# A change to a kernel

A Trainium2 kernel in Tile. Each change is traced through the code before it is run; then its result is given, and at the end why.

## The inputs

From the reference program:

~~~python
kernel_name = 'mk_gnn_ffn_d1_gnn_r8_61dbb5'
~~~

The reference program's inputs, by name, type and shape:

~~~text
x: float32 [1250, 512]
src: int32 [41250]
dst: int32 [41250]
L0_gnn_W1: float32 [128, 512]
L0_gnn_b1: float32 [128]
L0_gnn_W2: float32 [64, 128]
L0_gnn_b2: float32 [64]
L0_gnn_Wd1: float32 [128, 64]
L0_gnn_bd1: float32 [128]
L0_gnn_Wd2: float32 [256, 128]
L0_gnn_bd2: float32 [256]
L0_gnn_Wd3: float32 [512, 256]
L0_gnn_bd3: float32 [512]
L0_ffn_expert_weights: float32 [512, 2]
L0_ffn_expert_indices: int32 [512, 2]
L0_ffn_w1: float32 [8, 512, 256]
L0_ffn_w2: float32 [8, 256, 512]
~~~

## The kernel

This version passes the check below. Parts that the changes do not touch are left out, as marked.

~~~python
from contextlib import ExitStack
import concourse.bass as bass
import concourse.tile as tile
from concourse import mybir
from concourse.masks import make_identity
from concourse._compat import with_exitstack
F32 = mybir.dt.float32
F16 = mybir.dt.float16
BF16 = mybir.dt.bfloat16
U16 = mybir.dt.uint16
I32 = mybir.dt.int32
AF = mybir.ActivationFunctionType
OP = mybir.AluOpType
P = 128
LN_EPS = 1e-5
def kernel_body(tc, *args):
    nc = tc.nc
    with tc.tile_pool(name="flag", bufs=1) as pool:
        flag = pool.tile([1, 1], I32, name="flag")
        sorted_path(tc, flag, *args)
        missed = nc.values_load(flag[0:1, 0:1], min_val=0, max_val=1)
        with tc.If(missed == 1):
            general_path(tc, *args)
GN = 6
SL = 256
WIN = 896
GB = 8
# ... lines 28 to 35 stand in the diff
    tc: tile.TileContext,
    flag: bass.AP,
    x: bass.AP,
    src: bass.AP,
    dst: bass.AP,
    W1T: bass.AP,
# ... lines 42 to 50 left out
    ew: bass.AP,
    ei: bass.AP,
    w1: bass.AP,
    w2: bass.AP,
    out: bass.AP,
):
    nc = tc.nc
    N, D = x.shape
    E = src.shape[0]
    HID = W1T.shape[1]
    LAT = W2T.shape[1]
    D1 = Wd1T.shape[1]
    D2 = Wd2T.shape[1]
    NT = (N + P - 1) // P
    KD = D // P
    K2 = D2 // P
    TOK, TOPK = ew.shape
    TT = TOK // P
    NE, _, FF = w1.shape
    KF = FF // P
    assert HID == P and D1 == P and D == 512 and TOK == 512 and 2 * LAT == P
    NG = (N + GN - 1) // GN
    LASTG = (NG - 1) // SG * SG
    CG = (NG + 1) // 2
# ... lines 75 to 81 stand in the diff
    chunks = [(c, min(512, N - c)) for c in range(0, N, 512)]
# ... lines 83 to 92 stand in the diff
    wring = ctx.enter_context(tc.tile_pool(name="wring", bufs=WAHEAD))
    work = ctx.enter_context(tc.tile_pool(name="work", bufs=2))
    dram = ctx.enter_context(tc.tile_pool(name="dram", bufs=1, space=bass.MemoryType.DRAM))
    held = ctx.enter_context(tc.tile_pool(name="held", bufs=len(chunks), space=bass.MemoryType.PSUM))
    graph_only = ctx.enter_context(ExitStack())
    graph = graph_only.enter_context(tc.tile_pool(name="graph", bufs=1))
    ohp = graph_only.enter_context(tc.tile_pool(name="ohp", bufs=3))
    accs = graph_only.enter_context(tc.tile_pool(name="accs", bufs=2, space=bass.MemoryType.PSUM))
    mixed = graph_only.enter_context(tc.tile_pool(name="mixed", bufs=3, space=bass.MemoryType.PSUM))
    def held_bank(name):
        return held.tile([P, 512], F32, tag="held", name=name)
    def bank(name):
        return mixed.tile([P, 512], F32, tag="mixed", name=name)
    slope = (GN * E) // N
    half = WIN // 2
    last = E - WIN
    win = graph.tile([CG, 2, WIN], I32)
    rest = []
    for c in range(2):
# ... lines 112 to 114 left out
        cuts = sorted({0, lo, hi, inner[-1] + 1, CG})
        for a, b in zip(cuts[:-1], cuts[1:]):
            step = starts[a + 1] - starts[a] if b - a > 1 else 0
            assert all(starts[p] == starts[a] + step * (p - a) for p in range(a, b))
            piece = (
                win[a:b, c, :],
                bass.AP(tensor=dst.tensor, offset=dst.offset + starts[a], ap=[[step, b - a], [1, WIN]]),
# ... lines 122 to 124 left out
            else:
                rest.append(piece)
    for to, of in rest:
        nc.scalar.dma_start(out=to, in_=of)
    xs = big.tile([P, NT, D], F32)
    W1s = const.tile([P, KD, HID], F32)
    SOON = 5
    def load_x(t, q):
        q.dma_start(out=xs[: rows(t), t, :], in_=x[t * P : t * P + rows(t)])
    for t in range(SOON):
# ... lines 135 to 140 stand in the diff
    )
    iota_m = const.tile([P, P], F16)
    nc.gpsimd.iota(
        iota_m, pattern=[[1, P]], base=0, channel_multiplier=0, allow_small_or_imprecise_dtypes=True
    )
    iota_n = const.tile([P, GN, NT], F16)
    nc.gpsimd.iota(
        iota_n,
        pattern=[[TW, GN], [1, NT]],
# ... lines 150 to 157 left out
    nc.vector.tensor_scalar(node0, gi, float(GN), None, op0=OP.mult)
    first = const.tile([CG, 2], F32)
    nc.vector.tensor_scalar(first, gi, float(slope), float(half), op0=OP.mult, op1=OP.subtract)
    nc.vector.tensor_scalar(first, first, 0.0, float(last), op0=OP.max, op1=OP.min)
    lead = const.tile([CG, 2, 2], F32)
    nc.vector.tensor_scalar(lead[:, 0, :], gi, -float(GN), None, op0=OP.mult)
    nc.vector.tensor_scalar(lead[:, 1, :], gi, -float(GN * TW), None, op0=OP.mult)
# ... lines 165 to 168 left out
    eps = const.tile([P, 1], F32)
    nc.vector.memset(eps, LN_EPS)
    warm = const.tile([P, 1], F32)
    nc.scalar.activation(warm, eps, AF.Sqrt)
# ... lines 173 to 181 left out
    h2 = graph.tile([P, NT, LAT], F32)
    if NF < NT:
        edge = rows(NF) // 32 * 32
# ... lines 185 to 190 left out
    lates = [graph.tile([P, SG, NK], F16, name=f"on1_{i}") for i in range(3)]
    for late in lates:
        nc.vector.memset(late, 0.0)
    iota_d = graph.tile([P, 2, HT * CG, GN], F16)
    for c in range(2):
        nc.vector.tensor_copy(
            iota_d[:, c], iota_m[:, :GN].unsqueeze(1).broadcast_to([P, HT * CG, GN])
        )
    nc.vector.memset(iota_d[:, 0, CG:, :LATE], -1.0)
    nc.vector.memset(iota_d[:, 1, CG:LASTG, :LATE], -1.0)
    less = const.tile([CG, 2], F32)
    begin = const.tile([CG, 2], I32)
    sg = graph.tile([CG, 2, SL], I32)
    dg = graph.tile([CG, 2, SL], I32)
    winh = win.bitcast(U16).rearrange("p c (w two) -> p c w two", two=2)
    for c in range(2):
        junk = graph.tile([CG, WIN], F16, tag="junk", name=f"junk{c}")
        nc.vector.tensor_scalar(
# ... lines 209 to 213 left out
            op1=OP.add,
            accum_out=less[:, c : c + 1],
        )
        nc.vector.tensor_scalar(
            begin[:, c : c + 1],
            less[:, c : c + 1],
            first[:, c : c + 1],
            float(E - SL),
            op0=OP.add,
            op1=OP.min,
        )
        for a, to in ((dst, dg), (src, sg)):
            nc.gpsimd.indirect_dma_start(
                out=to[:, c, :],
                out_offset=None,
                in_=a.rearrange("(o e) -> o e", o=1),
                in_offset=bass.IndirectOffsetOnAxis(ap=begin[:, c : c + 1], axis=1),
            )
    PER = 512 // HID
    products = [held_bank(f"ph{j}") for j in range((NT + PER - 1) // PER)]
    def statistics(t):
        r = rows(t)
# ... lines 236 to 240 left out
    def center(t):
        r = rows(t)
        centered[t] = work.tile([P, D], F32, tag="xc", name=f"xc{t}")
# ... lines 244 to 246 left out
    def turned(t):
        r = rows(t)
# ... lines 249 to 251 left out
        pt = bank(f"pt{t}").rearrange("p (k r) -> p k r", k=KD)
        for k in range(KD):
            nc.tensor.transpose(pt[:, k, :r], xc[:r, k * P : (k + 1) * P], ident[:r, :r])
        xTs[t] = work.tile([P, KD, P], F32, tag="xT", name=f"xT{t}")
        nc.scalar.copy(xTs[t][:, :, :r], pt[:, :, :r])
    def product(t):
        r = rows(t)
        xT = xTs.pop(t)
        to = products[t // PER][:r, (t % PER) * HID : (t % PER + 1) * HID]
        for k in range(KD):
            nc.tensor.matmul(to, xT[:, k, :r], W1s[:, k, :], start=(k == 0), stop=(k == KD - 1))
# ... lines 263 to 265 left out
    def keys(c):
# ... lines 267 to 271 left out
        nc.scalar.activation(
            scaled, dg[:, c, :], AF.Identity, bias=lead[:, 1, c : c + 1], scale=float(TW)
# ... lines 274 to 290 left out
    def turn_keys(c, key_m, key_n, key_d):
        for key, to, name, copy in (
            (key_m, keys_m, "m", nc.scalar.copy),
            (key_n, keys_n, "n", nc.scalar.copy if c else nc.vector.tensor_copy),
            (key_d, keys_d, "d", nc.scalar.copy),
        ):
# ... lines 297 to 306 left out
            if name == "d":
                copy(to[:, c], view.unsqueeze(2).broadcast_to([P, HT * CG, 2]))
            else:
                view = view.rearrange("p (h g) -> p g h", h=HT)
                copy(to[:, c * CG : (c + 1) * CG], view.unsqueeze(3).broadcast_to([P, CG, HT, 4]))
    line = dram.tile([NT * P], F32, name="line")
    drow = big.tile([P, N], F32)
    rrow = win.rearrange("p c w -> p (c w)").bitcast(F32)[0:1, :N]
    ohd = graph.tile([P, HT, 2 * CG, GN], F16)
    def degree_rows(c):
        nc.vector.tensor_tensor(
# ... lines 318 to 321 left out
            .unsqueeze(3)
            .broadcast_to([P, HT, CG, GN // 2, 2]),
            op=OP.is_equal,
        )
    nodes = ohd.rearrange("p h g i -> p h (g i)")
    def degree_sums():
        pd = bank("pd")
        for t in range(NT):
            r = rows(t)
# ... lines 331 to 338 left out
        for r, ts in ((P, slice(0, NF)), (rows(NT - 1), slice(NF, NT))):
            nc.scalar.activation(root[:r, ts], pd[:r, ts], AF.Sqrt, bias=ones[:r])
        for r, ts in ((P, slice(0, NF)), (rows(NT - 1), slice(NF, NT))):
            nc.scalar.copy(deg[:r, ts], pd[:r, ts])
    def degree_row():
        for c, w in chunks:
            pr = bank(f"pr{c}")
# ... lines 346 to 350 left out
    def degree_inverse():
# ... lines 352 to 354 left out
        nc.sync.dma_start(
            out=drow, in_=bass.AP(tensor=line.tensor, offset=line.offset, ap=[[0, P], [1, N]])
# ... lines 357 to 359 left out
    def cut(h, parts, name):
        r, n = h.shape[0], h.free_size()
        low = work.tile([P, 512], F32, tag="low32", name=f"low{name}")[:r, :n]
        low = low.rearrange("p (a b) -> p a b", b=h.shape[2])
        nc.scalar.copy(parts[0], h)
        def middle():
            nc.vector.tensor_sub(low, h, parts[0])
            nc.scalar.copy(parts[1], low)
            cuts.append((slot[0], lambda: nc.vector.tensor_sub(parts[2], low, parts[1])))
        cuts.append((slot[0], middle))
    def cut_on():
        ready = [c for c in cuts if c[0] < slot[0]][:2]
        for c in ready:
# ... lines 373 to 379 left out
    def deviations(a, b):
        nc.scalar.activation(sd[:, a:b], mv[:, a:b, 1], AF.Sqrt, bias=eps)
    def scales(a, b):
        nc.vector.reciprocal(scale[:, a:b], sd[:, a:b])
        nc.vector.scalar_tensor_tensor(
            scale[:, a:b], scale[:, a:b], -1.0, dcol[:, a:b], op0=OP.mult, op1=OP.mult
        )
    def scaled_parts(j):
        ts = range(j * PER, min(NT, (j + 1) * PER))
        for t in ts:
            r = rows(t)
            nc.scalar.mul(
                hs[:r, t, :],
                products[j][:r, (t - ts[0]) * HID : (t - ts[0] + 1) * HID],
                scale[:r, t : t + 1],
            )
        s = slice(ts[0], ts[-1] + 1)
        cut(hs[:, s, :], [q[:, s, :] for q in hp], f"h{j}")
    T = big.tile([P, NT, NG * GN], BF16)
    supers = [(g, min(SG, NG - g)) for g in range(0, NG, SG)]
    def onehot(to, iota, key):
        n = iota.shape[1]
        j = key.shape[1]
        nc.vector.tensor_tensor(
            to.rearrange("p j (a f) -> p j a f", f=4),
            iota.rearrange("p (a f) -> p a f", f=4).unsqueeze(1).broadcast_to([P, j, n // 4, 4]),
            key.unsqueeze(2).broadcast_to([P, j, n // 4, 4]),
            op=OP.is_equal,
        )
    def source_rows(g0, ng):
        om = ohp.tile([P, SG * HT, P], F16, tag="om", name=f"om{g0}")
# ... lines 411 to 413 left out
    def target_rows(g0, ng):
        on0 = ohp.tile([P, SG, NK], F16, tag="on0", name=f"on0_{g0}")
        onehot(on0[:, :ng], iota_n, keys_n[:, g0 : g0 + ng, 0, :])
        on1 = lates[g0 // SG % len(lates)]
        n0 = LATE * NT if g0 < LASTG else 0
        onehot(on1[:, :ng, n0:], iota_n[:, n0:], keys_n[:, g0 : g0 + ng, 1, :])
        return on0, on1
    def count(g0, ng, oh, at):
        om, on0, on1 = oh
        acc = accs.tile([P, 512], F32, tag="acc", name=f"acc{g0}")
        for g in range(ng):
            n0 = g * NK
            nc.tensor.matmul(
                acc[:, n0 : n0 + NK], om[:, (at + g) * HT, :], on0[:, at + g, :], start=True, stop=False
            )
            nc.tensor.matmul(
                acc[:, n0 : n0 + NK],
                om[:, (at + g) * HT + 1, :],
                on1[:, at + g, :],
# ... lines 433 to 435 left out
        nc.scalar.copy(
            T[:, :, g0 * GN : (g0 + ng) * GN],
            acc[:, : ng * NK].rearrange("p (d t) -> p t d", t=NT),
        )
    pieces = []
    def fill(n):
        for _ in range(min(n, len(pieces))):
            pieces.pop(0)()
# ... lines 444 to 450 stand in the diff
        loops = []
        if hi > lo:
            loop = identb[:r, lo - t * P : hi - t * P]
            loops = [(s, m, loop, lo - c, hi - c) for s, m in stationaries]
# ... lines 455 to 461 stand in the diff
                stop=stop and i == len(order) - 1,
            )
    def first_layer(c, w):
        box = {}
        def part(t):
            if t == 0:
                box["ps"] = bank(f"l1_{c}")
                nc.tensor.matmul(
                    box["ps"][:, :w], b1r, rrow[:, c : c + w], start=True, stop=False
                )
            spread(box["ps"], c, w, t, [(q, HID) for q in hp], False, t == NT - 1)
        def finish():
            nc.scalar.activation(h1T[:, c : c + w], box["ps"][:, :w], AF.Relu)
        def second():
            p2 = bank(f"p2_{c}")
            ts = range(c // P, (c + w + P - 1) // P)
            for t in ts:
                r = rows(t)
                j = (t - ts[0]) * LAT
                nc.tensor.matmul(
                    p2[:r, j : j + LAT], h1T[:, t * P : t * P + r], W2s, start=True, stop=True
                )
            for t in ts:
                r = rows(t)
                j = (t - ts[0]) * LAT
                nc.scalar.mul(h2[:r, t, :], p2[:r, j : j + LAT], dcol2[:r, t : t + 1])
            s = slice(ts[0], ts[-1] + 1)
            cut(h2[:, s, :], [h2hm[:, s, :LAT], h2hm[:, s, LAT:], h2lo[:, s, :]], f"g{c}")
        pieces.extend([lambda t=t: part(t) for t in range(NT)])
        pieces.append(finish)
        pieces.append(second)
    sums = {}
    def second_parts(c, w, ts, thick):
        def part(t):
# ... lines 496 to 517 stand in the diff
    center(1)
    first_keys = keys(0)
    turned(0)
    turned(1)
    product(0)
    product(1)
# ... lines 524 to 533 left out
    W2s = const.tile([P, LAT], F32)
    nc.sync.dma_start(out=W2s, in_=W2T)
    Wd1s = const.tile([P, D1], F32)
    for k in range(2):
        nc.sync.dma_start(out=Wd1s[k * LAT : (k + 1) * LAT, :], in_=Wd1T)
# ... lines 539 to 543 left out
    nc.sync.dma_start(out=b1r, in_=b1.rearrange("(o f) -> o f", o=1))
    b2s = column(b2, LAT, "b2s")
    bd1s = column(bd1, D1, "bd1s")
    bd2s = [column(bd2[k * P : (k + 1) * P], P, f"bd2s{k}") for k in range(K2)]
    nc.sync.dma_start(out=Wd2s, in_=Wd2T)
    nc.sync.dma_start(out=Wd3s, in_=Wd3T.rearrange("(k p) f -> p k f", p=P))
# ... lines 550 to 557 stand in the diff
    bias1 = const.tile([P, 1], F32)
    def latent_bias():
        pb = bank("pb")
        nc.tensor.matmul(pb[:, 0:1], Wd1s[:LAT], b2s, start=True, stop=True)
        nc.scalar.activation(bias1, pb[:, 0:1], AF.Identity, bias=bd1s)
    BL = TT * TOPK
    oh = const.tile([P, BL, NE], F16)
    upto = const.tile([P, BL + 1, NE], F16)
    tri = const.tile([P, P], F16)
    every = const.tile([P, P], F16)
    ids = const.tile([P, BL], F32)
    info = const.tile([P, BL, 5], BF16)
    ranks = const.tile([P, BL, NE], F32)
# ... lines 571 to 581 stand in the diff
        pool.affine_select(
            out=tri,
            in_=tri,
            pattern=[[1, P]],
            compare_op=OP.is_gt,
            fill=0.0,
            base=0,
            channel_multiplier=-1,
        )
        pool.memset(every, 1.0)
        pool.memset(upto[:, 0, :], 0.0)
        pool.iota(
            row, pattern=[[0, 1]], base=0, channel_multiplier=1, allow_small_or_imprecise_dtypes=True
        )
        e = const.tile([P, TT, TOPK], F32, name="e")
        diff = const.tile([P, TT], F32, name="diff")
        share = const.tile([P, TT, TOPK], F32, name="share")
        a = const.tile([P, TT], F32, name="wa")
        b = const.tile([P, TT], F32, name="wb")
        pool.tensor_copy(e, eis)
        pool.tensor_sub(diff, e[:, :, 0], e[:, :, 1])
        pair = ids.rearrange("p (t k) -> p t k", k=TOPK)
# ... lines 604 to 611 stand in the diff
        for k in range(TOPK):
# ... lines 613 to 621 stand in the diff
            )
        run = oh
        for i, step in enumerate((1, 2, 4)):
            to = upto[:, 1:] if step == 4 else const.tile([P, BL, NE], F16, name=f"run{i}")
            pool.tensor_copy(to[:, :step], run[:, :step])
            pool.tensor_add(to[:, step:], run[:, step:], run[:, : BL - step])
            run = to
        base = const.tile([P, BL], F32, name="base")
        pool.iota(
            base,
            pattern=[[P, TT], [0, TOPK]],
            base=-TOK,
# ... lines 634 to 637 left out
        pool.tensor_copy(info[:, :, 1], row.broadcast_to([P, BL]))
        left = share.rearrange("p t k -> p (t k)")
# ... lines 640 to 643 left out
    def router_ranks():
        pr = bank("pr")[:, : BL * NE]
        nc.tensor.matmul(
            pr, every, upto[:, :BL].rearrange("p b e -> p (b e)"), start=True, stop=False
        )
        nc.tensor.matmul(pr, tri, oh.rearrange("p b e -> p (b e)"), start=False, stop=True)
        nc.scalar.copy(ranks, pr.rearrange("p (b e) -> p b e", e=NE))
    def router_places():
        pool.tensor_mul(ranks, ranks, oh)
        n = NE
        while n > 1:
            n //= 2
            pool.tensor_add(ranks[:, :, :n], ranks[:, :, :n], ranks[:, :, n : 2 * n])
        rank = ranks[:, :, 0]
        def new(name):
# ... lines 659 to 675 stand in the diff
        chunks_of = chunk.rearrange("p (t k) -> p t k", k=TOPK)
        pool.tensor_sub(refused[:, BL:], chunks_of[:, :, 0], chunks_of[:, :, 1])
        pool.tensor_single_scalar(refused[:, BL:], refused[:, BL:], 0.0, op=OP.is_equal)
        none = new("none")
        pool.tensor_single_scalar(none, refused[:, :BL], float(ST), op=OP.mult)
        pool.tensor_add(chunk, chunk, none)
        pool.tensor_single_scalar(none[:, :TT], refused[:, BL:], float(2 * ST), op=OP.mult)
        pool.tensor_add(chunks_of[:, :, 1], chunks_of[:, :, 1], none[:, :TT])
        in_chunk = const.tile([P, BL, ST], BF16, name="in_chunk")
        for b in range(BL):
            pool.tensor_scalar(
                at_row[:, b, :], iota_m, at[:, b : b + 1], None, op0=OP.is_equal
            )
            pool.tensor_scalar(
                in_chunk[:, b, :], iota_m[:, :ST], chunk[:, b : b + 1], None, op0=OP.is_equal
            )
        pool.tensor_tensor(
            parts,
            in_chunk.unsqueeze(2).broadcast_to([P, BL, 5, ST]),
            info.unsqueeze(3).broadcast_to([P, BL, 5, ST]),
# ... lines 696 to 723 stand in the diff
    plan = {
        (0, 0): both(product, 3) + [lambda: turn_keys(1, *late_keys)],
        (0, 2): both(statistics, 5),
        (0, 1): both(turned, 4, 5),
        (0, 3): both(statistics, 6) + both(degree_rows, 0, 1),
        (1, 0): both(product, 4) + [degree_sums] + both(turned, 6),
        (1, 2): [degree_inverse] + both(statistics, 7),
        (1, 1): [lambda: deviations(0, SPLIT)] + both(product, 5) + both(turned, 7),
        (1, 3): both(statistics, 8) + [lambda: scales(0, SPLIT), weights],
        (2, 0): both(product, 6) + both(turned, 8) + both(scaled_parts, 0),
        (2, 2): both(statistics, 9),
        (2, 1): [lambda: deviations(SPLIT, NT)] + both(product, 7) + both(turned, 9),
        (2, 3): [lambda: scales(SPLIT, NT)],
        (3, 0): both(product, 8) + both(scaled_parts, 1),
# ... lines 738 to 744 stand in the diff
    for k, (g0, ng) in enumerate(supers):
        om, on0, on1 = made.pop(k)
        for at in range(0, SG, GB):
            if k + 1 < len(supers):
                if at == 0:
                    ahead = (source_rows(*supers[k + 1]),)
                else:
                    made[k + 1] = (*ahead, *target_rows(*supers[k + 1]))
            if at < ng:
                count(g0 + at, min(GB, ng - at), (om, on0, on1), at)
# ... lines 755 to 766 stand in the diff
    def add_last_bias(t):
        r = rows(t)
        nc.vector.tensor_add(xs[:r, t, :], xs[:r, t, :], bd3s[:r])
    for t in range(TT):
        add_last_bias(t)
    begun = done // P
    half = TT + 2
    fill(len(pieces))
    first_layer(done, N - done)
    last = pieces.pop()
    def thick(c, ts):
        return second_parts(*c, ts, thick=True)
    def thin(c, ts):
        return second_parts(*c, ts, thick=False)
    pieces.extend(thick(c0, range(half)) + thin(c0, range(half)))
    pieces.append(last)
    pieces.extend(thick(c0, range(half, begun)) + thin(c0, range(half, begun)))
    pieces.extend(thick(c1, range(begun)))
    while pieces:
        fill(1)
        cut_on()
    while cuts:
        cut_on()
    pieces.extend(thin(c0, range(begun, NT)) + thick(c0, range(begun, NT)))
# ... lines 791 to 798 stand in the diff
    )
    def bank(name):
        return psum.tile([P, 512], F32, tag="ps", name=name)
    z, y1, y2 = {}, {}, {}
    def latent(c, w):
        z[c] = work.tile([P, 512], F32, tag="z", name=f"z{c}")
        nc.vector.tensor_mul(z[c][:, :w], sums[c][:, :w], drow[:, c : c + w])
    def decode1(c, w):
        p1 = bank(f"pd1_{c}")
# ... lines 808 to 810 left out
    def decode2(c, w):
        y2[c] = post.tile([P, K2, 512], F32, tag=f"y2_{c}", name=f"y2_{c}")
        for k in range(K2):
            p2 = bank(f"pd2_{c}_{k}")
# ... lines 815 to 818 left out
    def decode3(c, t):
        r = rows(t)
        p3 = bank(f"pd3_{t}")
# ... lines 822 to 831 left out
    x2 = post.tile([P, TT, D], F32)
    mv2 = post.tile([P, TT, 2], F32)
    sd2 = post.tile([P, TT], F32)
    rs2 = post.tile([P, TT], F32)
    x2d = dram.tile([TOK + 1, D], F32, name="x2d")
    zeros = post.tile([1, D], F32)
    pool.memset(zeros, 0.0)
    nc.sync.dma_start(out=x2d[TOK : TOK + 1, :], in_=zeros)
    xg = {}
    def second_stats(t):
# ... lines 842 to 844 left out
        nc.scalar.activation(sd2[:, t : t + 1], mv2[:, t, 1:2], AF.Sqrt, bias=eps)
    def second_norm(t):
        nc.vector.reciprocal(rs2[:, t : t + 1], sd2[:, t : t + 1])
        nc.vector.tensor_scalar(
# ... lines 849 to 853 left out
            op1=OP.mult,
        )
        nc.sync.dma_start(out=x2d[t * P : (t + 1) * P, :], in_=x2[:, t, :])
    def fetch(j):
        xg[j] = rings.tile([P, D], F32, tag="xg", name=f"xg{j}")
        pool.indirect_dma_start(
            out=xg[j],
            out_offset=None,
            in_=x2d[:],
            in_offset=bass.IndirectOffsetOnAxis(ap=tokens[:, j : j + 1], axis=0),
        )
    xgT = post.tile([P, KD, NE, CAP], F32)
    turns = [0]
    def second_turn(j):
        pt = bank(f"qt{j}").rearrange("p (k r) -> p k r", k=KD)
        for k in range(KD):
            nc.tensor.transpose(pt[:, k, :], xg[j][:, k * P : (k + 1) * P], ident)
# ... lines 871 to 927 stand in the diff
    latent(*c0)
    fill(4)
    pieces.extend(thin(c1, range(begun, NT)) + thick(c1, range(begun, NT)))
    pieces.extend(thick(c2, range(NT - 1)) + thin(c2, range(NT)) + thick(c2, range(NT - 1, NT)))
    fill(begun - 4 + 2 * (NT - begun))
    latent(*c1)
    decode1(*c0)
    for t in range(TT, NT):
        add_last_bias(t)
    fill(NT - 1)
    decode2(*c0)
    fill(len(pieces))
    latent(*c2)
    gelu = const.tile([P, 1], F32, name="gelu")
    for t in range(TT):
        decode3(0, t)
        second_stats(t)
        if t:
# ... lines 946 to 964 stand in the diff
            if fetched:
                fetch(fetched.pop(0))
    turn_next(0)
    covered = const.tile([P, 1], F32, name="covered")
    over = const.tile([P, 1], F32, name="over")
    nc.vector.tensor_reduce(covered, deg, mybir.AxisListType.X, OP.add)
    nc.vector.tensor_reduce(over, refused, mybir.AxisListType.X, OP.add)
    nc.vector.tensor_sub(covered, covered, over)
    turn_next(1)
    hidden(0)
# ... lines 975 to 992 stand in the diff
    tc: tile.TileContext,
    x: bass.AP,
    src: bass.AP,
    dst: bass.AP,
    W1T: bass.AP,
    b1: bass.AP,
# ... lines 999 to 1006 left out
    ew: bass.AP,
    ei: bass.AP,
    w1: bass.AP,
    w2: bass.AP,
    out: bass.AP,
):
    nc = tc.nc
    N, D = x.shape
    E = src.shape[0]
    HID = W1T.shape[1]
    LAT = W2T.shape[1]
    D1 = Wd1T.shape[1]
    D2 = Wd2T.shape[1]
    NT = (N + P - 1) // P
    NPAD = NT * P
    KD = D // P
    K2 = D2 // P
    TOK, TOPK = ew.shape
    TT = TOK // P
    NE, _, FF = w1.shape
    KF = FF // P
    assert HID == P and D1 == P and D == 512 and TOK == 512
    def rows(t):
        return min(P, N - t * P)
    chunks = [(c, min(512, N - c)) for c in range(0, N, 512)]
    NB = 3
    WB = (N + NB - 1) // NB
    blocks = [(b * WB, min(WB, N - b * WB)) for b in range(NB)]
    WAHEAD = 3
    const = ctx.enter_context(tc.tile_pool(name="gconst", bufs=1))
    big = ctx.enter_context(tc.tile_pool(name="gbig", bufs=1))
    wring = ctx.enter_context(tc.tile_pool(name="gwring", bufs=WAHEAD))
    ohp = ctx.enter_context(tc.tile_pool(name="gohp", bufs=2))
    work = ctx.enter_context(tc.tile_pool(name="gwork", bufs=2))
    psum = ctx.enter_context(tc.tile_pool(name="gpsum", bufs=8, space=bass.MemoryType.PSUM))
    def bank(name):
        return psum.tile([P, 512], F32, tag="ps", name=name)
# ... lines 1044 to 1047 left out
    edges_i = const.tile([P, 2, EC], I32)
    nc.vector.memset(edges_i, -1)
    for k, (a, q) in enumerate(((src, nc.sync), (dst, nc.scalar))):
# ... lines 1051 to 1069 left out
    eps = const.tile([P, 1], F32)
    nc.vector.memset(eps, LN_EPS)
    edges = const.tile([P, 2, EC], F32)
    nc.vector.tensor_copy(edges, edges_i)
    xs = big.tile([P, NT, D], F32)
    NF = N // P
    nc.sync.dma_start(out=xs[:, :NF, :], in_=x[: NF * P].rearrange("(t p) d -> p t d", p=P))
    if NF < NT:
        nc.sync.dma_start(out=xs[: rows(NF), NF, :], in_=x[NF * P :])
    W1s = const.tile([P, KD, HID], F32)
    nc.scalar.dma_start(out=W1s, in_=W1T.rearrange("(k p) f -> p k f", p=P))
    W2s = const.tile([P, LAT], F32)
    nc.scalar.dma_start(out=W2s, in_=W2T)
    Wd1s = const.tile([LAT, D1], F32)
# ... lines 1084 to 1086 left out
    Wd3s = const.tile([P, K2, D], F32)
# ... lines 1088 to 1093 left out
    b2s = column(b2, LAT, "b2s")
    bd1s = column(bd1, D1, "bd1s")
    bd2s = [column(bd2[k * P : (k + 1) * P], P, f"bd2s{k}") for k in range(K2)]
    bd3s = const.tile([P, D], F32)
    nc.scalar.dma_start(
        out=bd3s, in_=bass.AP(tensor=bd3.tensor, offset=bd3.offset, ap=[[0, P], [1, D]])
    )
    ews = const.tile([P, TT, TOPK], F32)
    nc.scalar.dma_start(out=ews, in_=ew.rearrange("(t p) k -> p t k", p=P))
    eis = const.tile([P, TT, TOPK], I32)
    nc.scalar.dma_start(out=eis, in_=ei.rearrange("(t p) k -> p t k", p=P))
    expert_w = {}
    def load_expert(e):
        if e < NE:
            a = wring.tile([P, KD, FF], F32, tag="w1", name=f"w1_{e}")
            nc.sync.dma_start(out=a, in_=w1[e].rearrange("(k p) f -> p k f", p=P))
            b = wring.tile([P, KF, D], F32, tag="w2", name=f"w2_{e}")
            nc.sync.dma_start(out=b, in_=w2[e].rearrange("(k p) f -> p k f", p=P))
            expert_w[e] = (a, b)
    for e in range(WAHEAD):
        load_expert(e)
    def normalised(t, r, name):
# ... lines 1116 to 1120 left out
        nc.scalar.activation(sd[:r], mv[:r, 1:2], AF.Sqrt, bias=eps[:r])
        rs = work.tile([P, 1], F32, tag="rs", name=f"{name}rs{t}")
        nc.vector.reciprocal(rs[:r], sd[:r])
        xn = work.tile([P, D], F32, tag="xn", name=f"{name}xn{t}")
        nc.vector.tensor_scalar(
            xn[:r], xs[:r, t, :], mv[:r, 0:1], rs[:r], op0=OP.subtract, op1=OP.mult
        )
        return xn
    def transposed(xn, r, to, name):
        pt = bank(name).rearrange("p (k r) -> p k r", k=KD)
        for k in range(KD):
            nc.tensor.transpose(pt[:, k, :r], xn[:r, k * P : (k + 1) * P], ident[:r, :r])
        nc.scalar.copy(to, pt[:, :, :r])
# ... lines 1134 to 1189 left out
    def spread(h, m, c, w, name):
        ps = bank(name)
        for t in range(NT):
            r = rows(t)
            nc.tensor.matmul(
                ps[:m, :w], h[:r, t, :m], T[:r, t, c : c + w], start=(t == 0), stop=(t == NT - 1)
            )
        u = work.tile([P, 512], F32, tag="u", name=f"u{name}")
        nc.vector.tensor_mul(u[:m, :w], ps[:m, :w], drow[:m, c : c + w])
        return u
# ... lines 1200 to 1264 left out
    def expert(e):
        hT = work.tile([P, KF, TOK], F32, tag="hT", name=f"hT{e}")
# ... lines 1267 to 1278 left out
    def combine(e, hT):
        for t in range(TT):
            py = bank(f"ey{e}_{t}")
# ... lines 1282 to 1298 left out
    hT = expert(0)
    for e in range(NE):
# ... lines 1301 to 1303 left out
        hT = ahead
# ... lines 1305 to 1311 left out
def kernel(**inputs):
# ... lines 1313 to 1319 left out
    for name in _INS:
# ... lines 1321 to 1323 left out
        args.append(
            nc.dram_tensor(f"in_{name}_dram", a.shape, _mybir.dt.from_np(a.dtype), kind="ExternalInput").ap()
        )
    shape = _np.shape(inputs["x"])
    args.append(nc.dram_tensor("out_dram", shape, _mybir.dt.float32, kind="ExternalOutput").ap())
# ... lines 1329 to 1332 left out
~~~

## The check

Each version is built for the chip and then run in the instruction-level simulator with its race detector on. The run must end, and the outputs must be finite and agree with the reference within bounds. A version can fail by a data race, a semaphore race, a deadlock, NaN or inf, wrong values, a read of memory that it has not written, or a refusal by the build. The simulator fills memory that was never written with NaN and refuses most reads of bytes that still belong to an earlier tile. Tile gives a tile its slot at its first write; tiles of one tag take their slots in the order in which the code first writes them, while other ready work may be reordered; a deadlock over slots is found when the kernel is built.

## Change 1, to the kernel above

~~~diff
--- before.py
+++ after.py
@@ -28,8 +28,9 @@
 SG = 16
 LATE = 2
 TW = 16
-DBL = 384
 CAP = 160
+SHARED = ((0, 1, 2, 3), (4, 5, 6), (7,))
+LAYER = (4, 8, 10, 12)
 @with_exitstack
 def sorted_path(
     ctx: ExitStack,
@@ -75,7 +76,7 @@
     NK = GN * NT
     HT = SL // P
     assert HT == 2 and CG <= P and NT <= TW and GB * NK <= 512
-    assert LATE * NT % 4 == 0 and NK % 4 == 0 and DBL % P == 0 and DBL % (SG * GN) == 0
+    assert LATE * NT % 4 == 0 and NK % 4 == 0
     def rows(t):
         return min(P, N - t * P)
     NF = N // P
@@ -83,10 +84,10 @@
     WAHEAD = 3
     MORE = 2
     REST = CAP - P
-    BAT = P // REST
-    ST = NE + NE // BAT
-    SLOTS = ST * P
-    assert TOPK == 2 and P % REST == 0 and NE % BAT == 0 and KF * CAP <= 512
+    ST = NE + len(SHARED)
+    share_of = {e: b for b, es in enumerate(SHARED) for e in es}
+    assert TOPK == 2 and REST == 32 and KF * CAP <= 512
+    assert sorted(share_of) == list(range(NE)) and all(len(es) * REST <= P for es in SHARED)
     ctx.enter_context(tc.manual_schedule())
     const = ctx.enter_context(tc.tile_pool(name="const", bufs=1))
     big = ctx.enter_context(tc.tile_pool(name="big", bufs=1))
@@ -135,6 +136,10 @@
         load_x(t, nc.sync)
         if t == 0:
             nc.sync.dma_start(out=W1s, in_=W1T.rearrange("(k p) f -> p k f", p=P))
+    ews = const.tile([P, TT, TOPK], F32)
+    eis = const.tile([P, TT, TOPK], I32)
+    nc.sync.dma_start(out=eis, in_=ei.rearrange("(t p) k -> p t k", p=P))
+    nc.sync.dma_start(out=ews, in_=ew.rearrange("(t p) k -> p t k", p=P))
     gi = const.tile([CG, 2], F32)
     nc.gpsimd.iota(
         gi, pattern=[[CG, 2]], base=0, channel_multiplier=1, allow_small_or_imprecise_dtypes=True
@@ -444,7 +449,7 @@
     h1T = graph.tile([P, N], F32)
     h2hm = big.tile([P, NT, 2 * LAT], BF16)
     h2lo = big.tile([P, NT, LAT], BF16)
-    def spread(ps, c, w, t, stationaries, start, stop):
+    def spread(ps, c, w, t, stationaries, start, stop, row0=0):
         r = rows(t)
         lo, hi = max(c, t * P), min(c + w, t * P + r)
         whole = [(s, m, T[:r, t, c : c + w], 0, w) for s, m in stationaries]
@@ -455,7 +460,7 @@
         order = whole + loops if start else loops + whole[::-1]
         for i, (s, m, moving, a, b) in enumerate(order):
             nc.tensor.matmul(
-                ps[:m, a:b],
+                ps[row0 : row0 + m, a:b],
                 s[:r, t, :m],
                 moving,
                 start=start and i == 0,
@@ -496,22 +501,26 @@
             if t == 0 and thick:
                 sums[c] = held_bank(f"l2_{c}")
             pair = (h2hm, 2 * LAT) if thick else (h2lo, LAT)
-            spread(sums[c], c, w, t, [pair], t == 0 and thick, t == NT - 1 and thick)
+            row0 = 0 if thick else t % 2 * LAT
+            spread(sums[c], c, w, t, [pair], t == 0 and thick, t == NT - 1 and thick, row0)
         return [lambda t=t: part(t) for t in ts]
     Wd2s = const.tile([P, D2], F32)
     Wd3s = const.tile([P, K2, D], F32)
     bd3s = const.tile([P, D], F32)
-    ews = const.tile([P, TT, TOPK], F32)
-    eis = const.tile([P, TT, TOPK], I32)
-    expert_w = {}
+    first_w, second_w = {}, {}
+    def ring_of(e):
+        return wring if e % (WAHEAD + MORE) < WAHEAD else wpost
+    def load_first(e):
+        if e < NE:
+            first_w[e] = ring_of(e).tile([P, KD, FF], F32, tag="w1", name=f"w1_{e}")
+            nc.sync.dma_start(out=first_w[e], in_=w1[e].rearrange("(k p) f -> p k f", p=P))
+    def load_second(e):
+        if e < NE:
+            second_w[e] = ring_of(e).tile([P, KF, D], F32, tag="w2", name=f"w2_{e}")
+            nc.sync.dma_start(out=second_w[e], in_=w2[e].rearrange("(k p) f -> p k f", p=P))
     def load_expert(e):
-        if e < NE:
-            ring = wring if e % (WAHEAD + MORE) < WAHEAD else wpost
-            a = ring.tile([P, KD, FF], F32, tag="w1", name=f"w1_{e}")
-            nc.sync.dma_start(out=a, in_=w1[e].rearrange("(k p) f -> p k f", p=P))
-            b = ring.tile([P, KF, D], F32, tag="w2", name=f"w2_{e}")
-            nc.sync.dma_start(out=b, in_=w2[e].rearrange("(k p) f -> p k f", p=P))
-            expert_w[e] = (a, b)
+        load_first(e)
+        load_second(e)
     statistics(0)
     center(0)
     statistics(1)
@@ -550,8 +559,6 @@
     nc.sync.dma_start(
         out=bd3s, in_=bass.AP(tensor=bd3.tensor, offset=bd3.offset, ap=[[0, P], [1, D]])
     )
-    nc.sync.dma_start(out=ews, in_=ew.rearrange("(t p) k -> p t k", p=P))
-    nc.sync.dma_start(out=eis, in_=ei.rearrange("(t p) k -> p t k", p=P))
     def weights():
         for e in range(WAHEAD):
             load_expert(e)
@@ -571,11 +578,11 @@
     refused = const.tile([P, BL + TT], F32)
     at_row = graph.tile([P, BL, P], BF16)
     parts = const.tile([P, BL, 5, ST], BF16)
-    lists = const.tile([P, 5, ST], F32)
+    lists = const.tile([P, 5, TOPK, ST], F32)
     row = const.tile([P, 1], F32)
     tokens = const.tile([P, ST], I32)
-    targets = const.tile([P, ST], I32)
-    wslot = const.tile([P, ST], F32)
+    targets = const.tile([P, TOPK, ST], I32)
+    wslot = const.tile([P, TOPK, ST], F32)
     pool = nc.gpsimd
     def router_pairs():
         pool.memset(tri, 1.0)
@@ -604,8 +611,6 @@
         pool.tensor_single_scalar(a, diff, 0.0, op=OP.max)
         pool.tensor_sub(pair[:, :, 0], e[:, :, 0], a)
         pool.tensor_add(pair[:, :, 1], e[:, :, 1], a)
-        pool.tensor_scalar(a, diff, 0.0, -float(2 * NE), op0=OP.is_equal, op1=OP.mult)
-        pool.tensor_add(pair[:, :, 0], pair[:, :, 0], a)
         def chosen(to, w, op):
             pool.tensor_single_scalar(to, diff, 0.0, op=op)
             pool.tensor_mul(to, to, w)
@@ -613,9 +618,18 @@
             chosen(a, ews[:, :, k], OP.is_lt)
             chosen(b, ews[:, :, 1 - k], OP.is_gt)
             pool.tensor_add(share[:, :, k], a, b)
-        pool.tensor_add(b, ews[:, :, 0], ews[:, :, 1])
-        chosen(a, b, OP.is_equal)
-        pool.tensor_add(share[:, :, 1], share[:, :, 1], a)
+        total = const.tile([P, TT], F32, name="total")
+        twice = const.tile([P, TOPK, TT], F32, name="twice")
+        pool.tensor_add(total, ews[:, :, 0], ews[:, :, 1])
+        pool.tensor_single_scalar(a, diff, 0.0, op=OP.is_equal)
+        pool.tensor_single_scalar(b, e[:, :, 0], float(NE - 1), op=OP.is_equal)
+        pool.tensor_mul(twice[:, 1, :], a, b)
+        pool.tensor_sub(twice[:, 0, :], a, twice[:, 1, :])
+        for k in range(TOPK):
+            pool.tensor_mul(a, twice[:, k, :], total)
+            pool.tensor_add(share[:, :, k], share[:, :, k], a)
+            pool.tensor_single_scalar(a, twice[:, 1 - k, :], -float(2 * NE), op=OP.mult)
+            pool.tensor_add(pair[:, :, k], pair[:, :, k], a)
         for b in range(BL):
             pool.tensor_scalar(
                 oh[:, b, :], iota_m[:, :NE], ids[:, b : b + 1], None, op0=OP.is_equal
@@ -659,17 +673,19 @@
             return const.tile([P, BL], F32, name=name)
         beyond, batch, chunk, at = new("beyond"), new("batch"), new("chunk"), new("at")
         pool.tensor_single_scalar(beyond, rank, float(P), op=OP.is_ge)
-        pool.tensor_single_scalar(batch, ids, float(BAT), op=OP.is_ge)
-        for b in range(2, NE // BAT):
-            pool.tensor_single_scalar(chunk, ids, float(b * BAT), op=OP.is_ge)
-            pool.tensor_add(batch, batch, chunk)
-        pool.tensor_single_scalar(chunk, batch, float(NE), op=OP.add)
-        pool.tensor_sub(chunk, chunk, ids)
+        pool.tensor_single_scalar(chunk, ids, -1.0, op=OP.mult)
+        pool.tensor_scalar(at, ids, float(REST), -float(P), op0=OP.mult, op1=OP.add)
+        for b in range(1, len(SHARED)):
+            e0 = SHARED[b][0]
+            pool.tensor_single_scalar(batch, ids, float(e0), op=OP.is_ge)
+            pool.tensor_add(chunk, chunk, batch)
+            pool.tensor_single_scalar(
+                batch, batch, float(REST * (SHARED[b - 1][0] - e0)), op=OP.mult
+            )
+            pool.tensor_add(at, at, batch)
+        pool.tensor_single_scalar(chunk, chunk, float(NE), op=OP.add)
         pool.tensor_mul(chunk, chunk, beyond)
         pool.tensor_add(chunk, chunk, ids)
-        pool.tensor_single_scalar(at, batch, -float(BAT), op=OP.mult)
-        pool.tensor_add(at, at, ids)
-        pool.tensor_scalar(at, at, float(REST), -float(P), op0=OP.mult, op1=OP.add)
         pool.tensor_mul(at, at, beyond)
         pool.tensor_add(at, at, rank)
         pool.tensor_single_scalar(refused[:, :BL], rank, float(CAP), op=OP.is_ge)
@@ -696,28 +712,33 @@
             op=OP.mult,
         )
     def router_lists():
-        pl = bank("pl")[:, : 5 * ST]
+        pl = bank("pl")
+        n = 5 * ST
         for b in range(BL):
             nc.tensor.matmul(
-                pl,
+                pl[:, b % TOPK * n : b % TOPK * n + n],
                 at_row[:, b, :],
                 parts[:, b].rearrange("p c j -> p (c j)"),
-                start=(b == 0),
-                stop=(b == BL - 1),
-            )
-        nc.scalar.copy(lists, pl.rearrange("p (c j) -> p c j", j=ST))
+                start=(b < TOPK),
+                stop=(b >= BL - TOPK),
+            )
+        nc.scalar.copy(
+            lists, pl[:, : TOPK * n].rearrange("p (k c j) -> p c k j", k=TOPK, j=ST)
+        )
     def router_tokens():
-        token, other = lists[:, 0, :], lists[:, 1, :]
+        token, other = lists[:, 0], lists[:, 1]
         pool.tensor_add(token, token, other)
-        pool.tensor_scalar(token, token, float(TOK), 0.0, op0=OP.add, op1=OP.max)
-        pool.tensor_single_scalar(token, token, float(TOK), op=OP.min)
-        pool.tensor_copy(tokens, token)
+        pool.tensor_single_scalar(token, token, float(TOK), op=OP.add)
+        pool.tensor_add(other[:, 0], token[:, 0], token[:, 1])
+        pool.tensor_scalar(other[:, 0], other[:, 0], -float(TOK), 0.0, op0=OP.add, op1=OP.max)
+        pool.tensor_single_scalar(other[:, 0], other[:, 0], float(TOK), op=OP.min)
+        pool.tensor_copy(tokens, other[:, 0])
         pool.tensor_single_scalar(other, token, float(TOK), op=OP.is_equal)
-        pool.tensor_mul(other, other, row.broadcast_to([P, ST]))
+        pool.tensor_mul(other, other, row.unsqueeze(2).broadcast_to([P, TOPK, ST]))
         pool.tensor_add(other, other, token)
         pool.tensor_copy(targets, other)
-        pool.tensor_add(wslot, lists[:, 4, :], lists[:, 3, :])
-        pool.tensor_add(wslot, wslot, lists[:, 2, :])
+        pool.tensor_add(wslot, lists[:, 4], lists[:, 3])
+        pool.tensor_add(wslot, wslot, lists[:, 2])
     def both(f, *ts):
         return [lambda t=t: f(t) for t in ts]
     SPLIT = PER * (NT // PER)
@@ -738,7 +759,7 @@
         (3, 1): both(product, 9) + both(scaled_parts, 2) + [degree_row],
     }
     router_pairs()
-    plan[(4, 1)] = [router_ranks, router_places]
+    plan[(2, 0)] = plan[(2, 0)] + [router_ranks, router_places]
     plan[(5, 1)] = [latent_bias]
     plan[(11, 1)] = [router_lists, router_tokens]
     done = 0
@@ -755,12 +776,12 @@
             for step in plan.get((k, at // GB), ()):
                 step()
             cut_on()
-            if k > 3:
-                fill(3 if k < 8 else 4)
+            if k >= LAYER[0]:
+                fill(3 if k < LAYER[1] else 4)
             for step in plan.get((k, 2 + at // GB), ()):
                 step()
         ready = min(N, (g0 + ng) * GN)
-        if ready - done >= DBL and ready < N:
+        if k + 1 in LAYER:
             first_layer(done, ready - done)
             done = ready
     c0, c1, c2 = chunks
@@ -791,8 +812,10 @@
     fill(len(pieces))
     graph_only.close()
     XG = 5
+    YB = 7
     post = ctx.enter_context(tc.tile_pool(name="post", bufs=1, reuse_waits="tile"))
     rings = ctx.enter_context(tc.tile_pool(name="rings", bufs=XG, reuse_waits="tile"))
+    ybufs = ctx.enter_context(tc.tile_pool(name="ybufs", bufs=YB, reuse_waits="tile"))
     wpost = ctx.enter_context(tc.tile_pool(name="wpost", bufs=MORE, reuse_waits="tile"))
     psum = ctx.enter_context(
         tc.tile_pool(name="psum", bufs=5, space=bass.MemoryType.PSUM, reuse_waits="tile")
@@ -871,57 +894,73 @@
         if j < NE:
             to = xgT[:, :, j, :P]
         else:
-            b = j - NE
-            to = xgT[:, :, b * BAT : (b + 1) * BAT, P:]
-            pt = pt.rearrange("p k (e r) -> p k e r", e=BAT)
+            es = SHARED[j - NE]
+            to = xgT[:, :, es[0] : es[0] + len(es), P:]
+            pt = pt[:, :, : len(es) * REST].rearrange("p k (e r) -> p k e r", r=REST)
         (nc.scalar.copy if turns[0] % 2 else nc.vector.tensor_copy)(to, pt)
         turns[0] += 1
     hT = {}
     def hidden(e):
-        hT[e] = post.tile([P, KF, CAP], F32, tag=f"hT{e % (BAT + 1)}", name=f"hT{e}")
+        hT[e] = post.tile([P, KF, CAP], F32, tag=f"hT{e % 5}", name=f"hT{e}")
         ph = held_bank(f"eh{e}")[:, : KF * CAP].rearrange("p (f s) -> p f s", f=KF)
         for f in range(KF):
             for k in range(KD):
                 nc.tensor.matmul(
                     ph[:, f, :],
-                    expert_w[e][0][:, k, f * P : (f + 1) * P],
+                    first_w[e][:, k, f * P : (f + 1) * P],
                     xgT[:, k, e, :],
                     start=(k == 0),
                     stop=(k == KD - 1),
                 )
         nc.scalar.activation(hT[e], ph, AF.Gelu)
-    def deliver(j, py):
-        y = rings.tile([P, D], F32, tag="y", name=f"y{j}")
-        cut_at = D // 2
-        nc.scalar.mul(y[:, cut_at:], py[:, cut_at:], wslot[:, j : j + 1])
-        nc.vector.tensor_scalar(y[:, :cut_at], py[:, :cut_at], wslot[:, j : j + 1], None, op0=OP.mult)
-        pool.indirect_dma_start(
+    def results(j):
+        es = (j,) if j < NE else SHARED[j - NE]
+        py = bank(f"ey{j}")
+        for f in range(KF):
+            for i, e in enumerate(es):
+                a, b, to = (0, P, py) if j < NE else (P, CAP, py[i * REST : (i + 1) * REST])
+                nc.tensor.matmul(
+                    to, hT[e][:, f, a:b], second_w[e][:, f, :], start=(f == 0), stop=(f == KF - 1)
+                )
+        n = P if j < NE else len(es) * REST
+        kinds = [k for k in range(TOPK) if es != ((NE - 1,), (0,))[k]]
+        y = {}
+        for k in kinds:
+            y[k] = ybufs.tile([P, D], F32, tag="y", name=f"y{j}_{k}")
+            if k:
+                nc.vector.tensor_scalar(
+                    y[k][:n], py[:n], wslot[:n, k, j : j + 1], None, op0=OP.mult
+                )
+            else:
+                nc.scalar.mul(y[k][:n], py[:n], wslot[:n, k, j : j + 1])
+        ready[j] = (es, n, y)
+    ready = {}
+    delivered = []
+    between = post.tile([1, 1], F32)
+    def deliver(k, j):
+        es, n, y = ready[j]
+        pool.memset(between, 0.0)
+        ins = pool.indirect_dma_start(
             out=out[:, :],
-            out_offset=bass.IndirectOffsetOnAxis(ap=targets[:, j : j + 1], axis=0),
-            in_=y,
+            out_offset=bass.IndirectOffsetOnAxis(ap=targets[:n, k, j : j + 1], axis=0),
+            in_=y[k][:n],
             in_offset=None,
             compute_op=OP.add,
-        )
-    def results(e):
-        py = bank(f"ey{e}")
-        for f in range(KF):
-            nc.tensor.matmul(
-                py, hT[e][:, f, :P], expert_w[e][1][:, f, :], start=(f == 0), stop=(f == KF - 1)
-            )
-        deliver(e, py)
-    def further_results(b):
-        py = bank(f"er{b}")
-        for f in range(KF):
-            for i in range(BAT):
-                e = b * BAT + i
-                nc.tensor.matmul(
-                    py[i * REST : (i + 1) * REST],
-                    hT[e][:, f, P:],
-                    expert_w[e][1][:, f, :],
-                    start=(f == 0),
-                    stop=(f == KF - 1),
-                )
-        deliver(NE + b, py)
+        ).ins
+        for k0, j0, es0, ins0 in delivered:
+            low, high = (es, es0) if k < k0 else (es0, es)
+            if k != k0 and j != j0 and low[0] < high[-1]:
+                order(ins, ins0)
+            else:
+                tc.declare_no_dep(ins, ins0, reason="rows of different tokens")
+        delivered.append((k, j, es, ins))
+    def order(ins, ins0):
+        tc.add_manual_dep(
+            ins,
+            ins0.name,
+            mybir.DependencyInfo(mybir.DependencyClass.Sync, mybir.DependencyReason.DATA),
+            reason="rows of a token in both",
+        )
     for e in range(WAHEAD, WAHEAD + MORE):
         load_expert(e)
     pieces.extend(thin(c1, range(begun)))
@@ -946,19 +985,19 @@
             second_norm(t - 1)
         if t == TT - 2:
             decode1(*c1)
-    nc.scalar.activation(gelu, eps, AF.Gelu)
     second_norm(TT - 1)
-    queue = [j for b in range(NE // BAT) for j in (b * BAT, NE + b, *range(b * BAT + 1, (b + 1) * BAT))]
+    queue = [j for b, es in enumerate(SHARED) for j in (es[0], NE + b, *es[1:])]
     fetched, made_up = list(queue), list(queue)
     for _ in range(XG):
         fetch(fetched.pop(0))
     decode1(*c2)
     decode2(*c1)
     decode2(*c2)
+    nc.scalar.activation(gelu, eps, AF.Gelu)
     for t in range(TT, NT):
         decode3(c1[0] if t < 2 * TT else c2[0], t)
     def turn_next(e):
-        need = {e, NE + e // BAT}
+        need = {e, NE + share_of[e]}
         while need & set(made_up):
             j = made_up.pop(0)
             second_turn(j)
@@ -975,18 +1014,28 @@
     pc = bank("pc")
     nc.tensor.matmul(pc[0:1, 0:1], covered, ones, start=True, stop=True)
     nc.vector.tensor_scalar(flag, pc[0:1, 0:1], float(E), None, op0=OP.not_equal)
-    for e in range(NE):
-        if e + 2 < NE:
-            turn_next(e + 2)
+    def first(e):
         if e + 1 < NE:
-            hidden(e + 1)
-        last_of_batch = e % BAT == BAT - 1
-        if last_of_batch and e == NE - 1:
-            further_results(e // BAT)
-        results(e)
-        if last_of_batch and e < NE - 1:
-            further_results(e // BAT)
-        load_expert(e + WAHEAD + MORE)
+            turn_next(e + 1)
+        if e:
+            hidden(e)
+            load_first(e + WAHEAD + MORE)
+    load_first(WAHEAD + MORE)
+    steps = (
+        "f1 s0 L0 f2 s1 L1 H1 f3 s2 L2 s3 s8 L8 H8 L3 H3 H2 f4 f5 s4 L4 H4 f6 s5 L5 s9 L9 s6 L6 H9 H5 f7"
+        " H6 s10 H10 s7 H7"
+    )
+    for step in steps.split():
+        what, j = step[0], int(step[1:])
+        if what == "f":
+            first(j)
+        elif what == "s":
+            results(j)
+            if j == NE:
+                for e in range(WAHEAD + MORE, NE):
+                    load_second(e)
+        else:
+            deliver("LH".index(what), j)
 @with_exitstack
 def general_path(
     ctx: ExitStack,
~~~

### Trace

1. Hunks in order.
 - Constants: `DBL` goes; `SHARED` and `LAYER = (4, 8, 10, 12)` come, and the assert on `DBL % P` goes.
 - `ST = NE + len(SHARED)` and `share_of` replace `BAT`.
 - `ews`, `eis` load earlier on the sync queue.
 - `spread` gains `row0`; thin parts write PSUM rows 0 or 64.
 - Expert weights split into `first_w`, `second_w`.
 - `lists`, `targets`, `wslot` gain a `TOPK` axis; pairs with equal experts are split by `twice`.
 - `chunk` and `at` arithmetic is redone for uneven batches.
 - `router_lists` runs two column groups in one `pl` bank.
 - `router_ranks`, `router_places` move to `(2, 0)`.
 - First-layer cuts follow `LAYER`.
 - `ybufs` pool is added; `results`, `deliver`, `order` and a step string replace the tail loop.

2. Sizes. The plan ends at `product, 9`, and `PER` is 512//128 = 4, so NT = 10 and N lies in 1153..1280. `SG = 16`, `GN = 6`: one super is 96 nodes. NK = 60 and GB*NK = 480, within 512. BL = 8, NE = 8, ST = 11.

3. `spread` with `row0`. Thick parts write 128 rows, and t = 0 has start. Thin parts have start False and write 64 rows from 0 or 64, legal column positions, with h2lo of 64 columns. The bits of both halves are set by the thick start, so they add. `Wd1s` holds Wd1T in both halves, so a low part in either half contributes once. This closes.

4. Pairs. Equal experts below 7 keep k = 0, and k = 1 gets -16; for expert 7 the reverse. `total` goes to the kept k. Expert 7 therefore never has an L entry and expert 0 never an H entry, which agrees with `kinds`. `chunk` becomes NE + batch when beyond: for id 5, 8 + 1 = 9. `at` for id 5 is 160 - 128 + 32*(0-4) = -96, plus rank 128 gives 32, the second block of slot 9. This closes.

5. First layer. The old rule cut at 384, 768 and 1152, each a multiple of 128. Now `if k + 1 in LAYER` gives `ready` = 384, 768, 960, 1152. Trips: (0, 384), (384, 384), (768, 192), (960, 192), then (1152, N-1152). Is every cut usable by `second`?

6. `second` uses `ts = range(c // P, (c + w + P - 1) // P)`. For c = 0, w = 384: tiles 0..2, columns 0..383, all written. For c = 768, w = 192: range(6, 1087//128 = 8), tiles 6 and 7. Tile 7 has `rows(7)` = 128 and reads `h1T[:, 896:1024]`. `finish` of this chunk wrote `h1T[:, 768:960]`. Columns 960..1023 are written by `finish` of the next chunk.

7. Could the next `finish` come first? `pieces` is a FIFO: ten parts, `finish`, `second`, and only then the parts that the call for 960 appends. `fill` does `pieces.pop(0)()`. So the matmul is emitted before the writer of columns 960..1023, and no dependency can make it wait for a later writer. `h1T = graph.tile([P, N], F32)` has no printed memset. The stationary operand holds 64 never-written columns, from which rows 64..127 of `p2` would be computed.

8. Would the final value be right all the same? The chunk at 960 has ts = range(7, 9), so tile 7 is computed again from complete columns, and h2 and its cuts are rewritten before layer two reads them. The outputs need not show it, but the read of unwritten bytes stands.

9. `router_lists`. The bank holds columns 0..54 for k = 0 and 55..109 for k = 1. `start=(b < TOPK)` gives b = 0 and b = 1 a start each. The Trainium skill (PSUM) states that a `first_mm` matmul clears the bits of the whole 2 KiB bank in the quadrants written. So b = 1 clears the bits of columns 0..54; b = 2, without start, finds them clear and overwrites b = 0's sum. Later b = 4 and 6 add. For k = 1, b = 3, 5, 7 add properly.

10. Consequence: list k = 0 loses token tile 0. Those slots become sinks, and the lower-expert share of tokens 0..127 never reaches `out`. On a chip that is a certain wrong value.

11. Weights. Experts 5, 6, 7 reuse `wring` slots of 0, 1, 2. `load_first(5)` follows `hidden(0)`, 6 follows `hidden(1)`, 7 follows `hidden(2)`. The `load_second` calls come after `s8`, the last reader of `second_w[0..2]`. No cycle.

12. `hT` tags e % 5: hidden(5) reuses tag 0, after `s0` and `s8`. hidden(6), hidden(7) reuse 1 and 2, also after `s8`. This closes without deadlock.

13. `deliver`. Between kinds with a possibly shared token, `order` adds a Sync edge. `declare_no_dep` covers the rest. Sinks go to row TOK + p, so two unordered L deliveries can both add zero to the same rows of `out`. These are overlapping accumulates whose completion nothing printed orders, so a race report is possible; the values added are zeros. How the detector treats a declared pair is not shown.

14. Result matmuls: output starts 0, 32, 64, 96 with M = 32 are separate quadrants, so their interleaved starts do not clear each other. With n = 96 or 32 rows, only written rows of `py` are read. In `second_turn`, only `len(es) * REST` columns of the transpose are copied. This closes.

15. Weighing. Two faults hold on every schedule: the read of `h1T` columns 960..1023 before any write (steps 6 and 7), and the lost partial sum (steps 9 and 10). A race on the sink rows is only possible. The `h1T` read comes with the piece of chunk 768, long before outputs are compared, and the check counts a read of unwritten memory as a failure. The forecast is that this read is met first.

Verdict before the run: it reads memory that it has not written, or goes out of bounds (chance of passing: 3 in 100).

### Result

The version read memory that it had not written, or went out of bounds.

~~~text
RuntimeError: Attempt to read data for sbuf tensor h1T_201 (id: 53) accessed memory that's partially uninitialized
~~~

## Trying a fix

Steps 6 and 7 found it: the partly uninitialized `h1T` is tile 7's operand, columns 896..1023, when only 0..959 are written. `second` must leave a cut tile to the next chunk. Step 9 adds that `start` at b = 1 clears list 0's bits; each list's matmuls must run consecutively.

~~~diff
--- before.py
+++ after.py
@@ -480,5 +480,5 @@
         def second():
             p2 = bank(f"p2_{c}")
-            ts = range(c // P, (c + w + P - 1) // P)
+            ts = range(c // P, NT if c + w == N else (c + w) // P)
             for t in ts:
                 r = rows(t)
@@ -715,5 +715,5 @@
         pl = bank("pl")
         n = 5 * ST
-        for b in range(BL):
+        for b in sorted(range(BL), key=lambda b: b % TOPK):
             nc.tensor.matmul(
                 pl[:, b % TOPK * n : b % TOPK * n + n],
~~~

The chunks now take tiles 0..2, 3..5, 6, 7..8 and 9, each once, after its last `h1T` column is written. In `pl`, b = 0, 2, 4, 6 finish before b = 1 clears the bits, and clearing leaves their data. No tile or byte is added. The main risk is a race between scatters declared independent that add zeros to the same sink rows, which the first fault would have hidden. Chance of passing: 72 in 100.

The patched version failed with a data race.

~~~text
RaceCondition: Single-core race (core 0)
READ(out_dram) without proper synchronization with prior op WRITE(out_dram) that updates DMASW7_49 to 32, but this READ only waited on DMASW7_49 >= 16. Both are SDMA packets (numbered per (queue, engine) ring, over the whole run, in the order their producers registered them): prior is packet #15 on SWDGE queue 0 (qPoolDynamic) engine 10; current is packet #16 on SWDGE queue 0 (qPoolDynamic) engine 10: same ring (engine 10), but no packet from #15 up to (not including) #16 carries DMB, and a bit on the later packet itself orders nothing before it. Remedy: DMB on the earlier packet (or one betwe [cut]
[cut]
~~~

### A second try, on top of the first

The first fault is gone and the race of step 13 shows. A write of `out` that brings DMASW7_49 to 32 is met by a read that waited only for 16; they are packets #15 and #16 of engine 10's ring, and the text is cut. By the printed calls, four edge gathers and nine fetches precede `L0`, and one fetch follows it, so the two are likely `L1` and `H1`. An empty position p of slot 1 has target TOK + p in both lists, and each scatter adds its zero there by reading and writing. Ring order does not put that read after the earlier write. `declare_no_dep` claims rows of different tokens, but any two scatters can share such rows. The repair here waits between them; five spare row blocks alone cannot separate nineteen scatters, and `order` takes every pair.

~~~diff
--- before.py
+++ after.py
@@ -948,11 +948,7 @@
             compute_op=OP.add,
         ).ins
-        for k0, j0, es0, ins0 in delivered:
-            low, high = (es, es0) if k < k0 else (es0, es)
-            if k != k0 and j != j0 and low[0] < high[-1]:
-                order(ins, ins0)
-            else:
-                tc.declare_no_dep(ins, ins0, reason="rows of different tokens")
-        delivered.append((k, j, es, ins))
+        for ins0 in delivered:
+            order(ins, ins0)
+        delivered.append(ins)
     def order(ins, ins0):
         tc.add_manual_dep(
@@ -960,5 +956,5 @@
             ins0.name,
             mybir.DependencyInfo(mybir.DependencyClass.Sync, mybir.DependencyReason.DATA),
-            reason="rows of a token in both",
+            reason="rows of a token or spare rows in both",
         )
     for e in range(WAHEAD, WAHEAD + MORE):
~~~

Every scatter now waits for the completion of all earlier ones, so its read of a shared spare row follows their writes. The edges point backwards in the code's own order, and `y` slots are freed by earlier scatters only, so no cycle should arise. The split by kind, the uneven shared slots and the early weight loads stay. Left are a wrong value or another race behind this one; neither was found in the arithmetic. Chance of passing: 82 in 100.

The patched version passed the check.

The run confirms both patches together (the patched version was not run on a chip); the reordered `router_lists` matmuls were never tested alone. Consecutive matmuls per list are one repair and not the only one: with `start` on b = 0 alone and `stop` on b = 7 alone, b = 1 would find its columns' bits already clear and overwrite there, and list 0's sum would stay. The second patch cures the race, since any two scatters may share a spare row. It gives up all their overlap, and a wait on the latest scatter alone would give the same chain. "likely `L1` and `H1`" rests partly on left-out lines. "five spare row blocks" becomes six at N = 1280.

## Why change 1 failed

Two rules decide it. A consumer may take a tile only when the writers of all the columns it reads stand before it in the code. The check enforces this for bytes never written; before the change every cut was a multiple of 128, from `DBL` 384, and rounding the chunk's end up to a tile took nothing extra.

The second rule concerns accumulating DMAs. The Trainium skill (DMA: Bandwidth & Descriptors) says that such a DMA reads its destination and writes it later with nothing holding the bytes, so an addition in between can be lost, and that the earlier one's semaphore must be waited for. The removed `deliver` made no independence claim; the change's `declare_no_dep` looked at tokens and left out the spare rows. In those rows every addend is zero, so an addition lost there should change no value of `out`; what the run shows is that the check refuses the unordered accesses, not that a sum came out wrong.

On a chip. The `h1T` read alone should do no lasting harm: it spoils only rows 64 to 127 of tile 7 in `p2`, and the code computes tile 7 again from complete columns and rewrites h2 and its cuts before layer two (not run).

The trace in hindsight. The forecast was right about the fault met first. Steps 5 to 7 decided it and hold: the cut at 960, the rounding up to tile 7, and the FIFO of `pieces`. The result settles the doubt of step 15 whether the read would be tolerated. Step 13 named the race on the sink rows as possible; the first try's run then reported a race on `out`, which step 15 had weighed as only possible. Steps 9 and 10, the cleared partial sum of list k = 0, were never reached with their lines as the change wrote them: the first try reordered those matmuls in the same patch that cured the read, so no run shows what those lines give. The PSUM page supports the clearing of the bits.

To carry over. When chunk cuts change from multiples of the tile size to other values, check each consumer that rounds the chunk's end up to a whole tile: the last tile may need columns that only the next chunk writes. Before declaring two accumulating scatters independent, compare all their target rows, the spare rows for empty slots included.
